# A change to a kernel

A Trainium2 kernel in raw Bass. Each change is traced through the code before it is run; then its result is given, and at the end why.

## The inputs

The reference program's inputs, by name, type and shape:

~~~text
x: float32 [4096, 512]
adj: float32 [4096, 4096]
L0_gnn_weight: float32 [512, 512]
L0_gnn_linear_i: float32 [1, 8, 64]
L0_gnn_linear_j: float32 [1, 8, 64]
L1_gnn_Wks: float32 [8, 512, 64]
L1_gnn_Wqs: float32 [8, 512, 64]
L1_gnn_Wvs: float32 [8, 512, 64]
L1_gnn_Wo: float32 [8, 64, 512]
~~~

## The kernel

This version passes the check below. Parts that the changes do not touch are left out, as marked.

~~~python
from contextlib import ExitStack
import numpy as np
import concourse.bass as bass
from concourse import mybir
F32 = mybir.dt.float32
BF16 = mybir.dt.bfloat16
F16 = mybir.dt.float16
ALU = mybir.AluOpType
ACT = mybir.ActivationFunctionType
X = mybir.AxisListType.X
ds = bass.ds
P = 128
N = 4096
D = 512
H = 8
F = D // H
KB = D // P
NT = N // P
CW = 512
C = N // CW
TC = CW // P
U = C * H
PIECES = N // CW
VG = 2 * F + 2
# ... lines 25 to 46 left out
    def sb(self, name, shape, dt):
        return self.ctx.enter_context(self.nc.sbuf_tensor(f"{self.tag}_{name}", shape, dt))
# ... lines 49 to 52 left out
def make_constants(nc, k):
    with ExitStack() as ctx:
# ... lines 55 to 72 left out
        def _(dve):
# ... lines 74 to 77 left out
            nc.vector.tensor_scalar(k.negbig[:], k.identf[:], -BIG / 2, None, ALU.mult)
            nc.vector.tensor_scalar(k.bias_hi[:], k.identf[:], hi, None, ALU.mult)
            nc.vector.tensor_scalar(k.bias_lo[:], k.identf[:], 8 * IDENTITY_BIAS - hi, None, ALU.mult)
            nc.vector.tensor_scalar(k.offdiag[:], k.identf[:], -1.0, 1.0, ALU.mult, ALU.add)
            nc.vector.memset(k.ones[:], 1.0)
def project_gat(nc, k, x, weight, linear_i, linear_j, scr):
    with ExitStack() as ctx:
# ... lines 85 to 158 left out
        def _(dve):
# ... lines 160 to 163 left out
            for kb in range(KB):
                for n in range(2):
                    link(nc.vector.tensor_tensor(wl[:], w[:, kb, :], lin[:, n, :], ALU.mult))
                    link(nc.vector.tensor_reduce(w2[:, kb, n * H:(n + 1) * H], wl[:].rearrange("p (h f) -> p h f", f=F), X, ALU.add))
# ... lines 168 to 182 left out
            nc.vector.tensor_scalar(k.mean_wh[:], ps_wh[:, 0, :], 1.0 / N, None, ALU.mult)
# ... lines 184 to 187 left out
        def _(act):
            act.sem_inc(wh_copied, 3)
            with act.Fori(0, C // 2) as i:
                for b in range(2):
                    for t in range(TC):
                        n = TC * (2 * i + b) + t
                        act.wait_ge(wh_done, n + 1)
                        nc.scalar.copy(wh[:, ds(n, 1), :].rearrange("p a d -> p (a d)"), ps_wh[:, t % 2, :]).then_inc(wh_copied, 1)
                        nc.scalar.copy(aij[:, ds(n, 1), :].rearrange("p a d -> p (a d)"), ps_a[:, t % 2, 0:2 * H]).then_inc(wh_copied, 1)
# ... lines 197 to 199 left out
def build_tables(nc, k, adj, scr):
    with ExitStack() as ctx:
# ... lines 202 to 204 left out
        t1 = s.sb("t1", [P, NT, H], F32)
        t2 = s.sb("t2", [P, NT, H], F32)
        vf = s.sb("vf", [P, 2, NT, H], F32)
        vg = s.sb("vg", [P, 2, NT, H], F32)
        vh = s.sb("vh", [P, 2, NT, H], F16)
# ... lines 210 to 213 left out
        prod = s.sb("prod", [P, 4, D], F32)
        tab = s.sb("tab", [P, 2, H, 2, VG], F16)
        loaded, chain, exped = s.sem("loaded"), s.sem("chain"), s.sem("exped")
        ready = s.sem("ready")
        ld = [s.sem(f"ld{i}") for i in range(2)]
        mult, high, low, stored = s.sem("mult"), s.sem("high"), s.sem("low"), [s.sem("stored0"), s.sem("stored1")]
        st, passed = s.sem("st"), s.sem("passed")
        stage = s.sb("stage", [P, 4, TC, CW], F32)
        none = s.sb("none", [P, 2, TC, CW], BF16)
        rowm = s.sb("rowm", [P, 2, TC, CW], BF16)
        colm = s.sb("colm", [P, 2, TC, CW], BF16)
        turned = s.ps("turned", [P, 2, TC, CW], BF16)
        adj_in = [s.sem(f"adj_in{i}") for i in range(4)]
        cast, masked, t_done, copied = (s.sem(n) for n in ("cast", "masked", "t_done", "copied"))
        row_out = [s.sem("row_out0"), s.sem("row_out1")]
        col_out = [s.sem("col_out0"), s.sem("col_out1")]
        block = ctx.enter_context(nc.Block())
        G = C * C
        assert G // 4 == NT // 2
        adj_v = adj.rearrange("(t p) (g j) -> p t g j", p=P, j=CW)
        row_v = scr.row_mask.rearrange("(t p) (g j) -> p t g j", p=P, j=CW)
        col_v = scr.no_edge_T.rearrange("(t p) (g j) -> p t g j", p=P, j=CW)
        bc = lambda ap, n: ap.unsqueeze(3).to_broadcast([P, NT, H, n]) if n else ap
        @block.sync
        def _(sp):
            def place(g):
                return ((g >> 3) & (C - 1)) * TC, g & (C - 1)
            def load_group(g, b):
                row, col = place(g)
                sp.dma_start(stage[:, b], adj_v[:, ds(row, TC), ds(col, 1), :].rearrange("p t a j -> p t (a j)")).then_inc(adj_in[b], 16)
            def store_group(g, b):
                row, col = place(g)
                sp.wait_ge(masked, g + 1)
                gate(sp, passed)
                sp.dma_start(row_v[:, ds(row, TC), ds(col, 1), :].rearrange("p t a j -> p t (a j)"), rowm[:, b % 2]).then_inc(row_out[b % 2], 16)
                sp.wait_ge(copied, g + 1 + 2)
                gate(sp, passed)
                sp.dma_start(col_v[:, ds(col * TC, TC), ds((g >> 3) & (C - 1), 1), :].rearrange("p t a j -> p t (a j)"),
                             colm[:, b % 2]).then_inc(col_out[b % 2], 16)
            for g in range(4):
                load_group(g, g)
            sp.dma_start(tops[:, 0:P], scr.top_wh.rearrange("p a -> (p a)").partition_broadcast(P)).then_inc(loaded, 16)
            sp.dma_start(tops[:, P:P + 2 * H], scr.top_a.rearrange("p a -> (p a)").partition_broadcast(P)).then_inc(loaded, 16)
            for b in range(2):
                sp.dma_start(wh[:, b, :], scr.wh[:, b, :]).then_inc(ld[b], 16)
            sp.wait_ge(ready, 1)
            sp.dma_start(scr.steep[:, :, :].rearrange("h p t -> p h t"), steep[:]).then_inc(st, 16)
            def store(i, b):
                sp.wait_ge(low, 2 * (2 * i + b + 1))
                gate(sp, passed)
                sp.dma_start(scr.gat_v[:, :, ds(2 * i + b, 1), :].rearrange("h p a v -> p h (a v)"),
                             tab[:, b].rearrange("p h z v -> p h (z v)")).then_inc(stored[b], 16)
            def groups(i, more):
                for b in range(4):
                    store_group(4 * i + b, b)
                    if more:
                        load_group(4 * i + b + 4, b)
            with sp.Fori(0, NT // 2 - 1) as i:
                groups(i, True)
                for b in range(2):
                    sp.wait_ge(mult, 2 * (2 * i + b + 1))
                    gate(sp, passed)
                    sp.dma_start(wh[:, b, :], scr.wh[:, ds(2 * i + b + 2, 1), :].rearrange("p a d -> p (a d)")).then_inc(ld[b], 16)
                    store(i, b)
            groups(G // 4 - 1, False)
            for b in range(2):
                store(NT // 2 - 1, b)
            sp.wait_ge(st, 16)
            for b in range(2):
                sp.wait_ge(stored[b], 16 * (NT // 2 + 1))
                sp.wait_ge(row_out[b], 16 * (G // 2 + 1))
                sp.wait_ge(col_out[b], 16 * (G // 2 + 1))
        @block.vector
        def _(dve):
            link = Chain(dve, chain)
            dve.sem_inc(row_out[0], 16)
            dve.sem_inc(row_out[1], 16)
            dve.sem_inc(t_done, 2)
            dve.wait_ge(loaded, 32)
            link(nc.vector.tensor_reduce(k.top_wh[:], tops[:, 0:P], X, ALU.max))
            link(nc.vector.tensor_scalar(k.top_wh[:], k.top_wh[:], 1e-30, None, ALU.max))
            link(nc.vector.reciprocal(inv[:], k.top_wh[:]))
            m_j = tops[:, P + H:P + 2 * H].unsqueeze(1).to_broadcast([P, NT, H])
# ... lines 297 to 305 stand in the diff
            odd = vf[:, 1].rearrange("p (a t) h -> p a t h", t=4)[:, :, 2:4, :]
            link(nc.vector.tensor_scalar(odd, odd, -1.0, None, ALU.mult))
            link(nc.vector.tensor_scalar(vg[:], vf[:], inv[:, 0:1], None, ALU.mult))
            link(nc.vector.tensor_copy(vh[:], vf[:]))
            link(nc.vector.tensor_tensor(vl[:], vf[:], vh[:], ALU.subtract))
            dve.sem_inc(ready, 1)
            with dve.Fori(0, NT // 2) as i:
                for b in range(4):
                    g = 4 * i + b
                    dve.wait_ge(adj_in[b], 16 * (i + 1))
                    dve.wait_ge(t_done, g + 1)
                    nc.vector.tensor_scalar(none[:, b % 2], stage[:, b], -2.0, 2.0, ALU.mult, ALU.add).then_inc(cast, 1)
                    dve.wait_ge(row_out[b % 2], 16 * (2 * i + b // 2 + 1))
                    nc.vector.tensor_scalar(rowm[:, b % 2], stage[:, b], BIG, -BIG, ALU.mult, ALU.add).then_inc(masked, 1)
                for b in range(2):
                    t = 2 * i + b
                    dve.wait_ge(ld[b], 16 * (i + 1))
                    for z in range(2):
                        nc.vector.tensor_tensor(prod[:, 2 * b + z, :].rearrange("p (h f) -> p h f", f=F),
                                                wh[:, b, :].rearrange("p (h f) -> p h f", f=F),
                                                vg[:, z, ds(t, 1), :].rearrange("p a h -> p h a").to_broadcast([P, H, F]),
# ... lines 327 to 333 stand in the diff
            act.sem_inc(col_out[0], 16)
            act.sem_inc(col_out[1], 16)
            act.sem_inc(stored[0], 16)
            act.sem_inc(stored[1], 16)
            act.wait_ge(chain, 4)
# ... lines 339 to 346 stand in the diff
                    g = 4 * i + b
                    act.wait_ge(t_done, g + 1 + 2)
                    act.wait_ge(col_out[b % 2], 16 * (2 * i + b // 2 + 1))
                    nc.scalar.copy(colm[:, b % 2], turned[:, b % 2]).then_inc(copied, 1)
                for b in range(2):
# ... lines 352 to 358 stand in the diff
        @block.tensor
        def _(pe):
            pe.sem_inc(copied, 2)
            with pe.Fori(0, G // 4) as i:
                for b in range(4):
                    g = 4 * i + b
                    pe.wait_ge(cast, g + 1)
                    pe.wait_ge(copied, g + 1)
                    for jt in range(TC):
                        for it in range(TC):
                            mm = pe.transpose(turned[:, b % 2, jt, it * P:(it + 1) * P],
                                              none[:, b % 2, it, jt * P:(jt + 1) * P], k.identb[:])
                    mm.then_inc(t_done, 1)
def gat(nc, k, x, scr):
    PAIRS = NT // 2
    RING = 8
    with ExitStack() as ctx:
        s = Space(nc, ctx, "g")
        strip = s.sb("strip", [P, NT, CW], BF16)
        vals = s.sb("vals", [P, 2, NT, 2 * VG], F16)
        steep = s.sb("steep", [P, 2, NT], F32)
        arow = s.sb("arow", [P, 2, CW], F32)
        minus_edges = s.sb("minus_edges", [P, PAIRS // 2, 2, CW], BF16)
# ... lines 382 to 388 stand in the diff
        rden = s.sb("rden", [P, TC, H], F32)
        xs = s.sb("xs", [P, TC, D], F32)
        y = s.sb("y", [P, TC, D], F32)
        y2 = s.sb("y2", [P, TC, D], F32)
        bn = s.sb("bn", [P, TC, 6], F32)
        mv = s.sb("mv", [P, TC, 2], F32)
        acc = s.ps("acc", [P, 2, TC, 512], F32)
        vals_in = [[s.sem(f"vals_in{half}{b}") for b in range(2)] for half in range(2)]
        rows_in = [s.sem("rows_in0"), s.sem("rows_in1")]
        strip_in = [s.sem(f"strip_in{g}") for g in range(PIECES)]
        x_in, stepped, masked, multiplied = s.sem("x_in"), s.sem("stepped"), s.sem("masked"), s.sem("multiplied")
        chain, evac, den_ready, summed = s.sem("chain"), s.sem("evac"), s.sem("den_ready"), s.sem("summed")
        y_ready, y_normed, y_out = s.sem("y_ready"), s.sem("y_normed"), s.sem("y_out")
        pchain, x_used, passed = s.sem("pchain"), s.sem("x_used"), s.sem("passed")
        passed_p, passed_v = s.sem("passed_p"), s.sem("passed_v")
        block = ctx.enter_context(nc.Block())
        strip_v = scr.no_edge_T.rearrange("(g t p) i -> p g t i", p=P, g=PIECES)
        x_v = x.rearrange("(n p) d -> p n d", p=P)
        y_v = scr.y.rearrange("(n p) d -> p n d", p=P)
        @block.sync
        def _(sp):
            def load_half(h, b, half):
                tiles = slice(half * NT // 2, (half + 1) * NT // 2)
                sp.dma_start(vals[:, b, tiles], scr.gat_v[h, :, tiles, :]).then_inc(vals_in[half][b], 16)
            def load_rows(c, h, b):
                sp.dma_start(steep[:, b], scr.steep[h]).then_inc(rows_in[b], 16)
                sp.dma_start(arow[:, b], scr.a_i[h, ds(c * CW, CW)].partition_broadcast(P)).then_inc(rows_in[b], 16)
            def load_piece(at, g):
                sp.dma_start(strip[:, g * TC:(g + 1) * TC, :], strip_v[:, g, :, ds(at, CW)]).then_inc(strip_in[g], 16)
            def chunk(c, last):
                after = (c + 1) * CW if isinstance(c, int) else sp.snap((c + 1) * CW)
                for h in range(H):
                    u, b = c * H + h, h % 2
                    more = not (last and h >= H - 2)
                    for g in range(PIECES):
                        if h == H - 1 and not last:
                            sp.wait_ge(masked, RING + PAIRS * u + 2 * (g + 1))
                            gate(sp, passed)
                            load_piece(after, g)
                        if g == PIECES // 2 - 1 and more:
                            sp.wait_ge(multiplied, RING + PAIRS * u + PAIRS // 2)
                            load_half((h + 2) % H, b, 0)
                    if more:
                        sp.wait_ge(stepped, PAIRS * (u + 1))
                        load_rows(c + (h + 2) // H, (h + 2) % H, b)
                        sp.wait_ge(multiplied, RING + PAIRS * (u + 1))
                        load_half((h + 2) % H, b, 1)
                    if h == H - 1 and not last:
                        sp.wait_ge(x_used, c + 1)
                        sp.dma_start(xs[:], x_v[:, ds((c + 1) * TC, TC), :]).then_inc(x_in, 16)
            load_rows(0, 0, 0)
            load_piece(0, 0)
            load_half(0, 0, 0)
            load_half(0, 0, 1)
            for g in range(1, PIECES):
                load_piece(0, g)
            load_rows(0, 1, 1)
            for half in range(2):
                load_half(1, 1, half)
            sp.dma_start(xs[:], x_v[:, 0:TC, :]).then_inc(x_in, 16)
            with sp.Fori(0, C - 1) as c:
                chunk(c, False)
            chunk(C - 1, True)
        @block.scalar
        def _(act):
            with act.Fori(0, U // 2) as i:
                for b in range(2):
                    u = 2 * i + b
                    act.wait_ge(rows_in[b], 32 * (i + 1))
                    for j in range(PAIRS):
                        act.wait_ge(masked, PAIRS * u + j + 1)
                        for t in range(2):
                            ins = nc.scalar.activation(step[:, j % RING, t, :], arow[:, b, :], ACT.Sigmoid, scale=STEEP,
                                                       bias=steep[:, b, 2 * j + t:2 * j + t + 1])
                        ins.then_inc(stepped, 1)
# ... lines 464 to 483 stand in the diff
                link(nc.vector.reciprocal(den[:], den[:]))
                nc.vector.tensor_scalar(rden[:], den[:], k.top_wh[:, 0:1], None, ALU.mult).then_inc(den_ready, 1)
            def norm_chunk(c):
                dve.wait_ge(y_ready, c + 1)
                for t in range(TC):
                    ins = nc.vector.bn_stats(bn[:, t, :], y2[:, t, :])
                link(ins)
                gate(dve, passed_v)
                for t in range(TC):
                    ins = nc.vector.bn_aggr(mv[:, t, :], bn[:, t, :])
                link(ins)
                nc.vector.tensor_copy(k.stats[:, ds(c * TC, TC), :], mv[:]).then_inc(y_normed, 1)
            def chunk(c, first):
                n = H * EVAC + 3 + 2
                link.at((c - 1) * n + (H - 1) * EVAC if not first else 0)
                for h in range(H):
                    for j in range(PAIRS):
                        p = PAIRS * (c * H + h) + j
                        if h == 0 and j % 2 == 0:
                            dve.wait_ge(strip_in[j // 2], 16 * (c + 1))
                        dve.wait_ge(stepped, p + 1)
                        if j % 2 == 0:
                            dve.wait_ge(multiplied, p + 2)
                        if j % 2 == 1 and h == 0:
                            nc.vector.tensor_scalar(minus_edges[:, j // 2], strip[:, 2 * j:2 * j + 2, :], 0.5, -1.0, ALU.mult, ALU.add)
                        ins = nc.vector.tensor_tensor(pos[:, j % RING], step[:, j % RING], strip[:, 2 * j:2 * j + 2, :], ALU.is_gt)
                        if j % 2 == 0:
                            ins = nc.vector.tensor_tensor(neg[:, j % RING // 2], step[:, j % RING], strip[:, 2 * j:2 * j + 2, :], ALU.is_equal)
                        ins.then_inc(masked, 1)
                        if j == 3 and h > 0:
                            evacuate(c, h - 1, (h - 1) % 2)
                        if j == 3 and h == 0 and not first:
                            evacuate(c - 1, H - 1, 1)
                            end_chunk(c - 1)
                        if j == 12 and h == 0 and not first:
                            norm_chunk(c - 1)
            dve.sem_inc(masked, RING)
            chunk(0, True)
            with dve.Fori(1, C) as c:
                chunk(c, False)
            link.at((C - 1) * (H * EVAC + 3 + 2) + (H - 1) * EVAC)
            evacuate(C - 1, H - 1, 1)
            end_chunk(C - 1)
            norm_chunk(C - 1)
        @block.tensor
        def _(pe):
            pe.sem_inc(multiplied, RING)
            def unit(u, i, b):
                for j in range(PAIRS):
                    if j % (PAIRS // 2) == 0:
                        pe.wait_ge(vals_in[j // (PAIRS // 2)][b], 16 * (i + 1))
                    pe.wait_ge(masked, RING + PAIRS * u + j + 1)
                    for t in range(2):
                        for it in range(TC):
                            rows = slice(it * P, (it + 1) * P)
                            if j % 2 == 0:
                                products = ((pos[:, j % RING, t, rows], 0, VG), (neg[:, j % RING // 2, t, rows], VG, 2 * VG))
                            else:
                                products = ((pos[:, j % RING, t, rows], 0, 2 * VG), (minus_edges[:, j // 2, t, rows], VG, 2 * VG))
                            for edges, lo, hi in products:
                                mm = pe.matmul(acc[:, b, it, lo:hi], edges, vals[:, b, 2 * j + t, lo:hi],
                                               start=j == 0 and t == 0 and lo == 0, stop=j == PAIRS - 1 and t == 1,
                                               skip_group_check=True)
                    mm.then_inc(multiplied, 1)
            unit(0, 0, 0)
            unit(1, 0, 1)
            with pe.Fori(1, U // 2) as i:
                for b in range(2):
                    pe.wait_ge(evac, 2 * i + b - 1)
                    unit(2 * i + b, i, b)
        @block.gpsimd
        def _(pool):
            def chunk(c, first):
                pool.wait_ge(den_ready, c + 1)
                if not first:
                    pool.wait_ge(y_normed, c)
                    pool.wait_ge(y_out, 16 * c)
                nc.gpsimd.tensor_tensor(y[:].rearrange("p t (h f) -> p (t h) f", f=F), num[:].rearrange("p t h f -> p (t h) f"),
                                        rden[:].rearrange("p t h -> p (t h)").unsqueeze(2).to_broadcast([P, TC * H, F]),
                                        ALU.mult).then_inc(pchain, 1)
                for t in range(TC):
                    nc.gpsimd.tensor_tensor(y2[:, t, :].rearrange("p (h f) -> p h f", f=F),
                                            lone[:, t, :].unsqueeze(2).to_broadcast([P, H, F]),
                                            k.mean_wh[:].rearrange("p (h f) -> p h f", f=F), ALU.mult).then_inc(pchain, 1)
                pool.wait_ge(pchain, (TC + 2) * c + TC + 1)
                pool.sem_inc(summed, 1)
                nc.gpsimd.tensor_tensor(y[:], y[:], y2[:], ALU.add).then_inc(pchain, 1)
                pool.wait_ge(pchain, (TC + 2) * (c + 1))
                pool.wait_ge(x_in, 16 * (c + 1))
                nc.gpsimd.tensor_tensor(y2[:], y[:], xs[:], ALU.add).then_inc(y_ready, 1)
# ... lines 574 to 580 left out
def project_heads(nc, k, Wks, Wqs, Wvs, scr):
    with ExitStack() as ctx:
# ... lines 583 to 649 left out
        def _(dve):
            link = Chain(dve, chain)
            link(nc.vector.tensor_scalar(tmp[:], k.stats[:, :, 1], EPS, None, ALU.add))
            dve.wait_ge(rooted, 1)
            link(nc.vector.reciprocal(rstd[:], root[:]))
            link(nc.vector.tensor_tensor(root[:], rstd[:], rstd[:], ALU.mult))
            link(nc.vector.tensor_tensor(root[:], root[:], tmp[:], ALU.mult))
            link(nc.vector.tensor_scalar(root[:], root[:], -0.5, 1.5, ALU.mult, ALU.add))
            link(nc.vector.tensor_tensor(rstd[:], rstd[:], root[:], ALU.mult))
# ... lines 659 to 662 left out
            with dve.Fori(0, C // 2) as i:
                for b in range(2):
# ... lines 665 to 667 left out
                    for t in range(TC):
                        nc.vector.tensor_scalar(x1[:, b, t, :], ys[:, b, t, :], k.stats[:, ds(c * TC + t, 1), 0:1].rearrange("p a s -> p (a s)"),
                                                rstd[:, ds(c * TC + t, 1)], ALU.subtract, ALU.mult).then_inc(normed, 1)
# ... lines 671 to 675 left out
                    for g in range(GROUPS):
                        dve.wait_ge(high, GROUPS * c + g + 1)
                        if g < 2 * KB:
                            nc.vector.tensor_tensor(lo[:, g % 4, :], ps[:, g % 4, :], hi[:, g % 4, :], ALU.subtract).then_inc(low, 1)
                        else:
                            t = g - 2 * KB
                            nc.vector.tensor_tensor(vv[:, b, :, t, 0:F], ps[:, g % 4, :].rearrange("p (h f) -> p h f", f=F),
                                                    vv[:, b, :, t, F:2 * F], ALU.subtract).then_inc(low, 1)
# ... lines 684 to 712 left out
        def _(act):
# ... lines 714 to 720 left out
            with act.Fori(0, C // 2) as i:
                for b in range(2):
                    c = 2 * i + b
                    for g in range(GROUPS):
                        act.wait_ge(done, GROUPS * c + g + 2)
                        if g < KB:
                            act.wait_ge(out[g % 4], 96 * c + 64)
                            nc.scalar.copy(hi[:, g % 4, :], ps[:, g % 4, :]).then_inc(high, 1)
                        elif g < 2 * KB:
                            act.wait_ge(out[g % 4], 96 * c + 64 + 32)
                            nc.scalar.copy(hi[:, g % 4, :], ps[:, g % 4, :]).then_inc(high, 1)
                        else:
# ... lines 733 to 735 left out
                            nc.scalar.copy(vv[:, b, :, t, F:2 * F], ps[:, g % 4, :].rearrange("p (h f) -> p h f", f=F)).then_inc(high, 1)
def attend(nc, k, scr):
# ... lines 738 to 742 left out
    with ExitStack() as ctx:
# ... lines 744 to 752 left out
        most = s.sb("most", [P, TC, N // WIDE], F32)
# ... lines 754 to 758 left out
        num = s.sb("num", [P, TC, F], F32)
# ... lines 760 to 763 left out
        acc = s.ps("acc", [P, 2, CW], F32)
# ... lines 765 to 769 left out
        scored, exped, low_done, multiplied = s.sem("scored"), s.sem("exped"), s.sem("low_done"), s.sem("multiplied")
# ... lines 771 to 805 left out
        def _(pool):
# ... lines 807 to 813 left out
            def fix(mask, arrived, done, c):
                pool.wait_ge(arrived, 16 * (c + 1))
                for t in range(TC):
                    ins = nc.gpsimd.tensor_tensor(mask[:, t, t * P:(t + 1) * P], mask[:, t, t * P:(t + 1) * P], k.offdiag[:], ALU.mult)
# ... lines 818 to 841 left out
        def _(pe):
# ... lines 843 to 852 left out
            def products(u, b, st):
# ... lines 854 to 856 left out
                for t in range(2):
                    for q in range(TC):
                        for e, skip in ((ehi, 0), (elo, F)):
                            mm = pe.matmul(acc[:, q // 2, q % 2 * VA + skip:(q % 2 + 1) * VA], e[:, st % ERING, t * CW + q * P:t * CW + (q + 1) * P],
# ... lines 861 to 863 left out
            def score(u, b, st):
                if not (isinstance(u, int) and u == 0 and st < 2):
                    pe.wait_ge(exped, STEPS * u + st - 1)
# ... lines 867 to 871 left out
                for t in range(2):
# ... lines 873 to 875 left out
                    if m < TC:
                        for part in (k.bias_hi, k.bias_lo):
                            pe.matmul(to[:, m * P:(m + 1) * P], part[:], k.identh[:], start=False, stop=False, skip_group_check=True)
# ... lines 879 to 914 left out
        def _(act):
            def copy_out(u):
                act.wait_ge(multiplied, STEPS * (u + 1))
                act.wait_ge(got_used, u + 1)
                nc.scalar.copy(got[:], acc[:, :, 0:2 * VA]).then_inc(copied, 1)
# ... lines 920 to 923 left out
            def unit(u, first):
                for st in range(STEPS):
# ... lines 926 to 930 left out
                    nc.scalar.activation(ehi[:, st % ERING], scores[:, st % 2], ACT.Exp, scale=0.125)
# ... lines 932 to 935 left out
                    nc.scalar.activation(e32[:, st % 2], scores[:, st % 2], ACT.Exp, scale=0.125).then_inc(exped, 1)
# ... lines 937 to 945 left out
        def _(dve):
# ... lines 947 to 955 left out
            def take_max(n):
                nc.vector.tensor_tensor_reduce(out=junk[:, n % 2], in0=rough[:].rearrange("p a m -> p (a m)"),
                                               in1=rows[:, n % TC, n // TC * WIDE:(n // TC + 1) * WIDE],
                                               scale=1.0, scalar=-3.0e38, op0=ALU.add, op1=ALU.max,
# ... lines 960 to 963 left out
            def place_max(u, b):
                dve.wait_ge(max_turned, u + 1)
                nc.vector.scalar_tensor_tensor(out=qB[F:F + TC, b, :].rearrange("p (a n) -> p a n", n=P),
                                               in0=rough[0:TC, 0:1, 0:P].to_broadcast([TC, TC, P]), scalar=-PSHIFT,
                                               in1=k.negblk[:].rearrange("p (a n) -> p a n", n=P),
                                               op0=ALU.add, op1=ALU.mult).then_inc(max_taken, 1)
            def evacuate(u):
                dve.wait_ge(copied, u + 1)
                g = got[:].rearrange("p a (q v) -> p (a q) v", v=VA)
                link(nc.vector.tensor_tensor(num[:], g[:, :, 0:F], g[:, :, F:2 * F], ALU.add))
# ... lines 974 to 976 left out
                nc.vector.tensor_tensor(o[:], num[:], rden[:].to_broadcast([P, TC, F]), ALU.mult).then_inc(o_ready, 1)
            def low_part(u, st):
                dve.wait_ge(exped, STEPS * u + st + 1)
                nc.vector.tensor_tensor(elo[:, st % ERING], e32[:, st % 2], ehi[:, st % ERING], ALU.subtract).then_inc(low_done, 1)
# ... lines 981 to 1015 left out
def finish(nc, k, Wo, scr, out):
    with ExitStack() as ctx:
# ... lines 1018 to 1072 left out
                if not (first and b == 0 and t < 2):
                    pe.wait_ge(y_added, n - 1)
                for kb in range(KB):
                    mm = pe.matmul(ps_y[:, t % 2, :], oT[:, t % 2, kb, :], wo[:, kb, :], start=kb == 0, stop=kb == KB - 1)
                mm.then_inc(y_done, 1)
            def pair(i, first):
                for b in range(2):
                    pe.wait_ge(c_in[b], 32 * (i + 1))
                    for t in range(TC):
                        tile(i, b, t, first)
            pair(0, True)
            with pe.Fori(1, C // 2) as i:
                pair(i, False)
        @block.vector
        def _(dve):
            link = Chain(dve, chain)
            LINKS = 7
            dve.sem_inc(z_out[0], 16)
            dve.sem_inc(z_out[1], 16)
            with dve.Fori(0, C // 2) as i:
                for b in range(2):
                    c = 2 * i + b
                    link.at(c * LINKS)
                    dve.wait_ge(c_in[b], 32 * (i + 1))
                    for t in range(TC):
                        n = TC * c + t
                        dve.wait_ge(y_done, n + 1)
                        nc.vector.tensor_tensor(y[:, b, t, :], ps_y[:, t % 2, :], xs[:, b, t, :], ALU.add).then_inc(y_added, 1)
                        dve.wait_ge(y_added, n + 1)
                        ins = nc.vector.bn_stats(bn[:, t, :], y[:, b, t, :])
                    link(ins)
                    gate(dve, passed_v)
                    for t in range(TC):
                        ins = nc.vector.bn_aggr(mv[:, t, :], bn[:, t, :])
                    link(ins)
                    nc.vector.tensor_scalar(tmp[:], mv[:, :, 1], EPS, None, ALU.add).then_inc(var_ready, 1)
                    dve.wait_ge(rooted, c + 1)
                    link(nc.vector.reciprocal(rstd[:], root[:]))
                    link(nc.vector.tensor_tensor(root[:], rstd[:], rstd[:], ALU.mult))
                    link(nc.vector.tensor_tensor(root[:], root[:], tmp[:], ALU.mult))
                    link(nc.vector.tensor_scalar(root[:], root[:], -0.5, 1.5, ALU.mult, ALU.add))
                    link(nc.vector.tensor_tensor(rstd[:], rstd[:], root[:], ALU.mult))
                    dve.wait_ge(z_out[b], 16 * (i + 1))
                    for t in range(TC):
                        ins = nc.vector.tensor_scalar(z[:, b, t, :], y[:, b, t, :], mv[:, t, 0:1], rstd[:, t:t + 1],
                                                      ALU.subtract, ALU.mult)
                    ins.then_inc(normed, 1)
        @block.scalar
        def _(act):
            def turn(c, t):
                act.wait_ge(t_done, TC * c + t + 1)
                nc.scalar.copy(oT[:, t % 2], turned[:, t % 2, :].rearrange("p (k n) -> p k n", k=KB)).then_inc(t_copied, 1)
            def take_root(c):
                act.wait_ge(var_ready, c + 1)
                nc.scalar.activation(root[:], tmp[:], ACT.Sqrt).then_inc(rooted, 1)
            for t in range(TC):
                turn(0, t)
            with act.Fori(1, C) as c:
                turn(c, 0)
                take_root(c - 1)
                for t in range(1, TC):
                    turn(c, t)
            take_root(C - 1)
class Kept:
    pass
def build(nc, x, adj, weight, linear_i, linear_j, Wks, Wqs, Wvs, Wo, out):
    k, scr = Kept(), Kept()
    with ExitStack() as ctx:
        s = Space(nc, ctx, "k")
        def dram(name, shape, dt):
            return nc.dram_tensor(f"scr_{name}", shape, dt, kind="Internal").ap()
        k.identf = s.sb("identf", [P, P], F32)
        k.identb = s.sb("identb", [P, P], BF16)
        k.identh = s.sb("identh", [P, P], F16)
        k.negbig = s.sb("negbig", [P, P], BF16)
        k.bias_hi = s.sb("bias_hi", [P, P], F16)
        k.bias_lo = s.sb("bias_lo", [P, P], F16)
        k.offdiag = s.sb("offdiag", [P, P], BF16)
        k.ones = s.sb("ones", [P, P], F32)
        k.negblk = s.sb("negblk", [TC, CW], F32)
# ... lines 1153 to 1160 stand in the diff
        scr.top_a = dram("top_a", (2 * H, 1), F32)
        scr.top_wh = dram("top_wh", (P, 1), F32)
        scr.wh = dram("wh", (P, NT, D), F32)
        scr.steep = dram("steep", (H, P, NT), F32)
        scr.gat_v = dram("gat_v", (H, P, NT, 2 * VG), F16)
        scr.row_mask = dram("row_mask", (N, N), BF16)
        scr.no_edge_T = dram("no_edge_T", (N, N), BF16)
        scr.y = dram("y", (N, D), F32)
        scr.x1 = dram("x1", (N, D), F32)
        scr.q_hi = dram("q_hi", (D, N), F16)
        scr.q_lo = dram("q_lo", (D, N), F16)
        scr.k_hi = dram("k_hi", (D, 2 * N), F16)
        scr.k_lo = dram("k_lo", (D, 2 * N), F16)
        scr.v = dram("v", (H, P, 2 * NT, VA), F16)
        scr.o = dram("o", (N, D), F32)
        make_constants(nc, k)
        project_gat(nc, k, x, weight, linear_i, linear_j, scr)
        build_tables(nc, k, adj, scr)
        gat(nc, k, x, scr)
        project_heads(nc, k, Wks, Wqs, Wvs, scr)
        attend(nc, k, scr)
        finish(nc, k, Wo, scr, out)
_INS = ["x", "adj", "L0_gnn_weight", "L0_gnn_linear_i", "L0_gnn_linear_j", "L1_gnn_Wks", "L1_gnn_Wqs", "L1_gnn_Wvs", "L1_gnn_Wo"]
def kernel(**inputs):
    import concourse.bacc as _bacc
    from concourse.bass_utils import run_bass_kernel_spmd as _run
    nc = _bacc.Bacc("TRN2", target_bir_lowering=False, num_devices=1)
    arrays, args = {}, []
    for name in _INS:
        a = np.ascontiguousarray(inputs[name])
        arrays[f"in_{name}"] = a
        args.append(nc.dram_tensor(f"in_{name}", a.shape, mybir.dt.from_np(a.dtype), kind="ExternalInput").ap())
    args.append(nc.dram_tensor("out_0", (N, D), F32, kind="ExternalOutput").ap())
    build(nc, *args)
    return _run(nc, [arrays], core_ids=[0]).results[0]["out_0"]
~~~

## The check

Each version is built for the chip and then run in the instruction-level simulator with its race detector on. The run must end, and the outputs must be finite and agree with the reference within bounds. A version can fail by a data race, a semaphore race, a deadlock, NaN or inf, wrong values, a read of memory that it has not written, or a refusal by the build. The simulator fills memory that was never written with NaN and refuses most reads of bytes that still belong to an earlier tile.

## Change 1, to the kernel above

~~~diff
--- before.py
+++ after.py
@@ -297,9 +297,9 @@
             link(nc.vector.tensor_tensor(shift[:], k.a_j[:], m_j, ALU.subtract))
             link(nc.vector.tensor_tensor(t1[:], k.a_i[:], m_j, ALU.add))
             link(nc.vector.tensor_scalar(t2[:], t1[:], SLOPE, None, ALU.mult))
-            link(nc.vector.tensor_tensor(k.alpha[:], t1[:], t2[:], ALU.max))
-            link(nc.vector.tensor_tensor(t1[:], t1[:], k.alpha[:], ALU.subtract))
-            link(nc.vector.tensor_tensor(t2[:], t2[:], k.alpha[:], ALU.subtract))
+            link(nc.vector.tensor_tensor(k.row_factors[:, :, :, 0], t1[:], t2[:], ALU.max))
+            link(nc.vector.tensor_tensor(t1[:], t1[:], k.row_factors[:, :, :, 0], ALU.subtract))
+            link(nc.vector.tensor_tensor(t2[:], t2[:], k.row_factors[:, :, :, 0], ALU.subtract))
             nc.vector.tensor_scalar(steep[:], k.a_j[:].rearrange("p t h -> p h t"), STEEP, None, ALU.mult).then_inc(ready, 1)
             dve.wait_ge(exped, 4)
             link(nc.vector.tensor_scalar(vf[:], vf[:], VSCALE, None, ALU.mult))
@@ -327,7 +327,7 @@
                                                 ALU.mult).then_inc(mult, 1)
                     for z in range(2):
                         dve.wait_ge(high, 2 * t + z + 1)
-                        nc.vector.tensor_tensor(tab[:, b, :, z, F:2 * F], prod[:, 2 * b + z, :].rearrange("p (h f) -> p h f", f=F),
+                        nc.vector.tensor_tensor(tab[:, b, :, z, F + 1:2 * F + 1], prod[:, 2 * b + z, :].rearrange("p (h f) -> p h f", f=F),
                                                 tab[:, b, :, z, 0:F], ALU.subtract).then_inc(low, 1)
         @block.scalar
         def _(act):
@@ -339,8 +339,8 @@
             nc.scalar.activation(vf[:, 0], shift[:], ACT.Exp).then_inc(exped, 1)
             nc.scalar.activation(vf[:, 1], shift[:], ACT.Exp, scale=SLOPE).then_inc(exped, 1)
             act.wait_ge(chain, 9)
-            nc.scalar.activation(k.alpha[:], t1[:], ACT.Exp).then_inc(exped, 1)
-            nc.scalar.activation(k.beta[:], t2[:], ACT.Exp).then_inc(exped, 1)
+            nc.scalar.activation(k.row_factors[:, :, :, 0], t1[:], ACT.Exp).then_inc(exped, 1)
+            nc.scalar.activation(k.row_factors[:, :, :, 1], t2[:], ACT.Exp).then_inc(exped, 1)
             act.wait_ge(ready, 2)
             with act.Fori(0, NT // 2) as i:
                 for b in range(4):
@@ -352,7 +352,7 @@
                     t = 2 * i + b
                     act.wait_ge(stored[b], 16 * (i + 1))
                     for z in range(2):
-                        nc.scalar.copy(tab[:, b, :, z, 2 * F:2 * F + 1], vh[:, z, ds(t, 1), :].rearrange("p a h -> p h a"))
+                        nc.scalar.copy(tab[:, b, :, z, F:F + 1], vh[:, z, ds(t, 1), :].rearrange("p a h -> p h a"))
                         nc.scalar.copy(tab[:, b, :, z, 2 * F + 1:VG], vl[:, z, ds(t, 1), :].rearrange("p a h -> p h a"))
                         act.wait_ge(mult, 2 * t + z + 1)
                         nc.scalar.copy(tab[:, b, :, z, 0:F], prod[:, 2 * b + z, :].rearrange("p (h f) -> p h f", f=F)).then_inc(high, 1)
@@ -382,7 +382,8 @@
         step = s.sb("step", [P, RING, 2, CW], BF16)
         pos = s.sb("pos", [P, RING, 2, CW], BF16)
         neg = s.sb("neg", [P, RING // 2, 2, CW], BF16)
-        part = s.sb("part", [P, 2, TC, VG], F32)
+        scaled = s.sb("scaled", [P, TC, 2, VG], F32)
+        part = s.sb("part", [P, TC, 2, F + 1], F32)
         num = s.sb("num", [P, TC, H, F], F32)
         den = s.sb("den", [P, TC, H], F32)
         lone = s.sb("lone", [P, TC, H], F32)
@@ -464,20 +465,19 @@
         @block.vector
         def _(dve):
             link = Chain(dve, chain)
-            EVAC = 4
+            EVAC = 3
             def evacuate(c, h, b):
                 u = c * H + h
                 dve.wait_ge(multiplied, RING + PAIRS * (u + 1))
-                link(nc.vector.tensor_tensor(part[:, 0], acc[:, b, :, 0:VG],
-                                             k.alpha[:, ds(c * TC, TC), h:h + 1].to_broadcast([P, TC, VG]), ALU.mult))
-                nc.vector.tensor_tensor(part[:, 1], acc[:, b, :, VG:2 * VG],
-                                        k.beta[:, ds(c * TC, TC), h:h + 1].to_broadcast([P, TC, VG]), ALU.mult).then_inc(evac, 1)
+                nc.vector.tensor_tensor(scaled[:], acc[:, b, :, 0:2 * VG].rearrange("p q (z v) -> p q z v", z=2),
+                                        k.row_factors[:, ds(c * TC, TC), h, :].unsqueeze(3).to_broadcast([P, TC, 2, VG]),
+                                        ALU.mult).then_inc(evac, 1)
                 dve.wait_ge(evac, u + 1)
-                link(nc.vector.tensor_tensor(part[:, 0], part[:, 0], part[:, 1], ALU.add))
+                link(nc.vector.tensor_tensor(part[:], scaled[:, :, :, 0:F + 1], scaled[:, :, :, F + 1:VG], ALU.add))
                 if h == 0 and not (isinstance(c, int) and c == 0):
                     dve.wait_ge(summed, c)
-                link(nc.vector.tensor_tensor(num[:, :, h, :], part[:, 0, :, 0:F], part[:, 0, :, F:2 * F], ALU.add))
-                link(nc.vector.tensor_tensor(den[:, :, h:h + 1], part[:, 0, :, 2 * F:2 * F + 1], part[:, 0, :, 2 * F + 1:VG], ALU.add))
+                link(nc.vector.tensor_tensor(num[:, :, h, :], part[:, :, 0, 0:F], part[:, :, 1, 0:F], ALU.add))
+                link(nc.vector.tensor_tensor(den[:, :, h:h + 1], part[:, :, 0, F:F + 1], part[:, :, 1, F:F + 1], ALU.add))
             def end_chunk(c):
                 link(nc.vector.tensor_scalar(lone[:], den[:], 0.0, None, ALU.is_equal))
                 link(nc.vector.tensor_tensor(den[:], den[:], lone[:], ALU.add))
@@ -1153,8 +1153,7 @@
         k.mean_wh = s.sb("mean_wh", [P, D], F32)
         k.a_i = s.sb("a_i", [P, NT, H], F32)
         k.a_j = s.sb("a_j", [P, NT, H], F32)
-        k.alpha = s.sb("alpha", [P, NT, H], F32)
-        k.beta = s.sb("beta", [P, NT, H], F32)
+        k.row_factors = s.sb("row_factors", [P, NT, H, 2], F32)
         k.top_wh = s.sb("top_wh", [P, 1], F32)
         k.stats = s.sb("stats", [P, NT, 2], F32)
         scr.a_i = dram("a_i", (H, N), F32)
~~~

### Trace

1. The diff in order.
- build_tables, vector: the max goes to `k.row_factors[:, :, :, 0]` instead of `k.alpha`, and two subtractions read it there.
- build_tables, vector: the low part goes to `tab[..., F+1:2F+1]` instead of `F:2F`.
- build_tables, scalar: two exps write slots 0 and 1 of `row_factors`.
- build_tables, scalar: the `vh` copy goes to column F instead of 2F.
- gat: new `scaled` [P,4,2,130] F32; `part` becomes [P,4,2,65] F32.
- gat, vector: `EVAC` 4 to 3; one multiply over both halves of `acc`, then adds with new slices; semaphores `chain` and `evac`.
- build: `alpha` and `beta` replaced by `row_factors` [P,32,8,2].

2. Does the scratch use of slot 0 collide with the exp that overwrites it? Links counted from the top: reduce 1, max with 1e-30 2, reciprocal 3, shift 4, t1 5, t2 6, max 7, `t1 - row_factors` 8, `t2 - row_factors` 9. The scalar side has `act.wait_ge(chain, 9)` before `activation(k.row_factors[:, :, :, 0], t1[:], ACT.Exp)`. The ninth link is the last read of slot 0, and the number of links is unchanged. The overwrite is ordered by that wait.

3. Who writes each byte of `row_factors` before gat reads it? Slot 0 is written by the third exp and slot 1 by the fourth, over all 32×8 pairs. The vector engine passes `dve.wait_ge(exped, 4)`, and the four increments are one per exp. gat reads both slots with no third index. Stride-2 fp32 operands are 8-byte steps at 4-byte-aligned addresses, legal in SBUF. Slot 0 holds what `alpha` held and slot 1 what `beta` held.

4. Are all 130 columns of each `tab` row covered, once each? F = 64. The high copy writes 0..63, the `vh` copy writes 64, the vector subtraction writes 65..128, the `vl` copy writes 129. That is 64+1+64+1 = 130 with no overlap. The fp16 destination now starts at element 65, byte 130 within its row; SBUF requires only element alignment, which the Trainium skill states under "SBUF — State Buffer".

5. Could the vector write of `tab[:, b]` pass the store still reading the slot? The vector engine waits `high >= 2t+z+1`. For t=0, z=0 that is 1, raised by the scalar copy that stands behind `act.wait_ge(stored[b], 16)`, met by the seeded 16. For t=2 (i=1, b=0) the value is 5, behind `stored[0] >= 32`, so the first store has landed. For t=31, z=1 it is 64, behind `stored[1] >= 256`. The store waits `low >= 2(t+1)`, and each `low` follows a `high` that stands behind the two small copies on the scalar's queue. The moved columns keep that order: ScalarE is strict FIFO as the skill states, and `low` covers the vector columns. What `gate` adds is left out.

6. Does the tensor engine depend on column order? It reads `vals[..., lo:hi]` with bounds 0, 130 and 260 and writes the same columns of `acc`. A permutation inside each 130 carries straight through. The start flag is set only at j=0, t=0, lo=0; this clears the bank's bits, and the columns 130..259 are then overwritten and afterwards accumulated. The diff leaves those groups as they were.

7. Shapes of the new multiply. `acc[:, b, :, 0:260]` is [P,4,260], split to [P,4,2,130] with steps 512, 130, 1. `row_factors[:, ds(4c,4), h, :]` is [P,4,2]; `unsqueeze(3)` and the broadcast give [P,4,2,130] with steps 16, 1, 0. `scaled[:]` is [P,4,2,130]. That is three dims beyond the partition for each. The skill on DVE scalar operands names the layout `s3s3d3_tt`, three 3-D patterns, and the SBUF page gives partitions a separate count, so three free dims fit. Only one input is PSUM. Each q stays in its own 2 KiB bank, 1040 bytes used.

8. Values. For row q, `scaled[q,z] = factor_z * acc_z`. `part[q,z,0:65]` adds columns 0..64 to 65..129, pairing high feature f with low feature f and column 64 (`vh`) with column 129 (`vl`). Then `num` adds z=0 and z=1 over 0..63, and `den` adds column 64 of both. The old code computed alpha times half 0 plus beta times half 1, then high plus low: the same four terms in another fp32 order. The difference is rounding. Shapes [P,4,64] and [P,4,1] match `num[:, :, h, :]` and `den[:, :, h:h+1]`.

9. Does the chain arithmetic match? evacuate now holds three links: `part`, `num`, `den`. end_chunk holds three (is_equal, add, reciprocal) and norm_chunk two. n = 8·3+3+2 = 29. Chunk 0 performs seven evacuations: 21 links. Chunk 1 starts `link.at(0·29 + 21)`: 21. During chunk 1: one evacuation (24), end (27), norm (29), seven evacuations (50); chunk 2 starts at 29+21 = 50. Chunk 7 starts at 6·29+21 = 195, and the tail at 7·29+21 = 224, which is 195+29. The counts agree; the body of `Chain` is left out, but its use of one count per link is fixed by these formulas.

10. With the first multiply's link removed, is any read left uncovered? The single multiply increments `evac`, and `dve.wait_ge(evac, u + 1)` precedes the add that reads `scaled`. u=0 waits 1, u=1 waits 2, u=63 waits 64; the multiply is the only incrementer. Its next overwrite of `scaled` follows the three waited links. `part` is rewritten only after the previous `num` and `den` links. The skill warns that DRAIN does not protect a same-engine read-after-write, and here a semaphore stands at every such pair.

11. Could PE overwrite `acc` early? Unit u waits `evac >= u-1`: unit 2 waits 1, unit 3 waits 2, unit 63 waits 62. Bank group b was last used by unit u-2, whose evac value is u-1. That increment now means both halves were read. During the read PE may run unit u+1 in the other four banks, so no bank is shared. The multiply itself waits `multiplied >= 8+16(u+1)`, the end of unit u.

12. Does `num` still wait for gpsimd? `dve.wait_ge(summed, c)` remains before `num` for h=0; for c=1 it needs 1, raised after the chunk 0 product has passed its `pchain` wait. `part` and `scaled` are not touched by gpsimd. Space grows by 2080 bytes per partition in gat: tables there come to about 167 KB plus roughly 11 KB kept, well below 208 KiB.

13. Weighing: no printed line leaves a fault. The riskiest new access is the joint multiply reading both halves of `acc` into `scaled`; `dve.wait_ge(evac, u + 1)` orders its consumer and PE's `evac` wait orders the reuse. The residual risk is a builder limit on a broadcast operand with three free dims. The forecast is that the version passes.

Verdict before the run: it passes the check (chance of passing: 93 in 100).

### Result

The version passed the check.

## Why change 1 passed

A near version was refused by the build:

~~~text
AssertionError: tensor_tensor: in0 and in1 cannot both be in PSUM; an instruction reads at most one non-scalar input from PSUM (copy one to SBUF first)
  line 464, in gat: @block.vector
  line 520, in _: chunk(0, True)
  line 513, in chunk: evacuate(c, h - 1, (h - 1) % 2)
  line 472, in evacuate: nc.vector.tensor_tensor(part[:, 0], both[:, :, :, 0, :], both[:, :, :, 1, :], ALU.add).then_inc(evac, 1)
~~~

From that version to this one:

~~~diff
--- before.py
+++ after.py
@@ -383,5 +383,6 @@
         pos = s.sb("pos", [P, RING, 2, CW], BF16)
         neg = s.sb("neg", [P, RING // 2, 2, CW], BF16)
-        part = s.sb("part", [P, 2, TC, 2, F + 1], F32)
+        scaled = s.sb("scaled", [P, TC, 2, VG], F32)
+        part = s.sb("part", [P, TC, 2, F + 1], F32)
         num = s.sb("num", [P, TC, H, F], F32)
         den = s.sb("den", [P, TC, H], F32)
@@ -469,13 +470,13 @@
                 u = c * H + h
                 dve.wait_ge(multiplied, RING + PAIRS * (u + 1))
-                both = acc[:, b, :, 0:2 * VG].rearrange("p q (z l v) -> p q z l v", z=2, l=2)
-                nc.vector.tensor_tensor(part[:, 0], both[:, :, :, 0, :], both[:, :, :, 1, :], ALU.add).then_inc(evac, 1)
+                nc.vector.tensor_tensor(scaled[:], acc[:, b, :, 0:2 * VG].rearrange("p q (z v) -> p q z v", z=2),
+                                        k.row_factors[:, ds(c * TC, TC), h, :].unsqueeze(3).to_broadcast([P, TC, 2, VG]),
+                                        ALU.mult).then_inc(evac, 1)
                 dve.wait_ge(evac, u + 1)
-                link(nc.vector.tensor_tensor(part[:, 1], part[:, 0],
-                                             k.row_factors[:, ds(c * TC, TC), h, :].unsqueeze(3).to_broadcast([P, TC, 2, F + 1]), ALU.mult))
+                link(nc.vector.tensor_tensor(part[:], scaled[:, :, :, 0:F + 1], scaled[:, :, :, F + 1:VG], ALU.add))
                 if h == 0 and not (isinstance(c, int) and c == 0):
                     dve.wait_ge(summed, c)
-                link(nc.vector.tensor_tensor(num[:, :, h, :], part[:, 1, :, 0, 0:F], part[:, 1, :, 1, 0:F], ALU.add))
-                link(nc.vector.tensor_tensor(den[:, :, h:h + 1], part[:, 1, :, 0, F:F + 1], part[:, 1, :, 1, F:F + 1], ALU.add))
+                link(nc.vector.tensor_tensor(num[:, :, h, :], part[:, :, 0, 0:F], part[:, :, 1, 0:F], ALU.add))
+                link(nc.vector.tensor_tensor(den[:, :, h:h + 1], part[:, :, 0, F:F + 1], part[:, :, 1, F:F + 1], ALU.add))
             def end_chunk(c):
                 link(nc.vector.tensor_scalar(lone[:], den[:], 0.0, None, ALU.is_equal))
~~~

The rule that decides the case is stated by both the message and the Trainium skill's PSUM page: a VectorE instruction takes at most one tensor input from PSUM. The skill adds that on trn2 a second one is read as zeros with no error; that chip result was not run here.

The near version added the two halves straight out of the accumulator: `both[:, :, :, 0, :]` and `both[:, :, :, 1, :]` are both views of `acc`, and the build refused that `tensor_tensor`. This version multiplies first. Its first input is `acc[:, b, :, 0:2 * VG]` in PSUM, its second is `k.row_factors[:, ds(c * TC, TC), h, :]` in SBUF, and the result goes to `scaled` in SBUF. The high plus low add then reads `scaled[:, :, :, 0:F + 1]` and `scaled[:, :, :, F + 1:VG]`, both SBUF.

The order also holds. `.then_inc(evac, 1)` sits on the only instruction that reads `acc`. `dve.wait_ge(evac, u + 1)` stands before the add, and PE's `pe.wait_ge(evac, 2 * i + b - 1)` stands before each reuse of a half of `acc`. Three links remain per evacuation, which `EVAC = 3` matches. The moved table columns fill 0 to 129 exactly once, so the paired halves carry the same meaning.

The trace in hindsight. The forecast was right. Step 7 decided the point on which the near version failed, with "Only one input is PSUM". Steps 8 to 11 closed the values, the count of 29 links per chunk, the read of `scaled` and the reuse of `acc`. Step 9 rested on the body of `Chain`, which is left out, and step 5 left `gate` open for the same reason. The pass settles, for the build and simulator, the doubt in step 13 about a broadcast operand with three free dims; the chip was not run.

To carry over. When a change fuses or reorders the arithmetic that evacuates a matmul accumulator on VectorE, check the memory of both tensor inputs of each instruction: at most one may be in PSUM. Then recount the links and confirm that the semaphore releasing the banks covers their last reader; here it sits on it.
